# A change to a kernel

A Trainium2 kernel in raw Bass. Each change is traced through the code before it is run; then its result is given, and at the end why.

## The inputs

From the reference program:

~~~python
kernel_name = 'mk_vit_tower_cls_d2_tok_img1024_r4_776dd8'
~~~

The reference program's inputs, by name, type and shape:

~~~text
x: float32 [16, 3, 256, 256]
cls_tok: float32 [1, 1, 256]
L0_tok_learnable_weights: float32 [3]
L0_attn_Wq: float32 [256, 256]
L0_attn_Wk: float32 [256, 64]
L0_attn_Wv: float32 [256, 64]
L0_attn_Wo: float32 [256, 256]
L0_ffn_router_w: float32 [256, 4]
L0_ffn_router_b: float32 [4]
L0_ffn_w1: float32 [4, 256, 1024]
L0_ffn_w3: float32 [4, 256, 1024]
L0_ffn_w2: float32 [4, 1024, 256]
L1_attn_W_kqv: float32 [256, 768]
L1_attn_b_kqv: float32 [768]
L1_attn_W_proj: float32 [256, 256]
L1_attn_b_proj: float32 [256]
L1_attn_slopes: float32 [16]
L1_ffn_w_gate: float32 [1024, 256]
L1_ffn_w_up: float32 [1024, 256]
L1_ffn_w_down: float32 [256, 1024]
~~~

## The kernel

This version passes the check below. Parts that the changes do not touch are left out, as marked.

~~~python
from contextlib import ExitStack
import numpy as np
import concourse.bass as bass
from concourse import mybir
ALU = mybir.AluOpType
ACT = mybir.ActivationFunctionType
AX = mybir.AxisListType
F32 = mybir.dt.float32
F16 = mybir.dt.float16
BF16 = mybir.dt.bfloat16
P = 128
B, CH, HW = 16, 3, 256
D = HW
NT = 2 * B + 1
CLS = 2 * B
# ... lines 16 to 48 left out
def tokenizer(nc, H, x, cls_tok, learn, c16, c32, cw):
    with ExitStack() as ctx:
# ... lines 51 to 60 left out
        T3 = H[:, 0:12, :].rearrange("p (j c) w -> p j c w", c=2)
# ... lines 62 to 66 left out
        SUMS = s.sb("SUMS", [P, 3, 6], F32)
# ... lines 68 to 124 left out
        def _(pool):
# ... lines 126 to 129 left out
            def front(k, j):
# ... lines 131 to 136 left out
                pool.tensor_tensor(T3[:, j], S1[:, :, PAD - 1:PAD + HW - 1], S1[:, :, PAD:PAD + HW], ALU.add).then_inc(row3, 1)
# ... lines 138 to 151 left out
        def _(act):
# ... lines 153 to 165 left out
            def root(k, q, jj):
                act.wait_ge(e2, k + 1)
                nc.scalar.activation(GY2[:, q], GX2[:, q], ACT.Sqrt, accum_out=SUMS[:, 0, jj:jj + 1]).then_inc(edge, 1)
# ... lines 169 to 189 left out
        def _(pe):
# ... lines 191 to 197 left out
            def step(n, par, last):
                for c in range(CH):
# ... lines 200 to 215 left out
                    band(G[1], q, 0, lambda r: T3[:, j, r, :], True, True, C32).then_inc(full[1], 1)
# ... lines 217 to 223 left out
        def _(dve):
# ... lines 225 to 238 left out
            def back(k, j):
# ... lines 240 to 243 left out
                nc.vector.tensor_reduce(SUMS[:, 1, j:j + 1], G[2][q][:], AX.X, ALU.add, apply_absolute_value=True).then_inc(lp_sum, 1)
# ... lines 245 to 248 left out
            def finish(k, j):
                q = j % 2
                dve.wait_ge(devw, k + 1)
                nc.vector.tensor_tensor_reduce(out=DW[:, q], in0=DW[:, q], in1=DV[:, q], scale=1.0, scalar=0.0,
                                               op0=ALU.mult, op1=ALU.add, accum_out=SUMS[:, 2, j:j + 1]).then_inc(var, 1)
            for c in range(CH):
                front(c, c)
            def step(n, par, last):
# ... lines 257 to 265 left out
                nc.vector.tensor_scalar(SC1[:, 0:3], SUMS[:, 2, a], 0.58, None, ALU.mult).then_inc(score_part, 1)
                dve.wait_ge(score_part, n * 2 + 1)
                nc.vector.scalar_tensor_tensor(out=SC2[:, 0:3], in0=SUMS[:, 1, a], scalar=0.21, in1=SC1[:, 0:3],
                                               op0=ALU.mult, op1=ALU.add).then_inc(score_part, 1)
                dve.wait_ge(score_part, n * 2 + 2)
                nc.vector.scalar_tensor_tensor(out=SCORE[:, bass.ds(n * 3, 3)], in0=SUMS[:, 0, a], scalar=0.42, in1=SC2[:, 0:3],
# ... lines 272 to 291 left out
            nc.vector.memset(H[:, CLS, :], 0.0).then_inc(fused, 1)
            dve.wait_ge(fused, 3)
            nc.vector.tensor_copy(H[0:B, CLS, :], CLSROW[:])
# ... lines 295 to 332 left out
def normalize(nc, stage, H, XH, XL, ident):
    with ExitStack() as ctx:
# ... lines 335 to 341 left out
        turned = s.sem("turned")
# ... lines 343 to 349 left out
        def _(act):
            st.scalar(nc, act)
            def step(n, par, last):
                act.wait_ge(turned, CR + n + 1)
                nc.scalar.activation(XH[:, :, bass.ds(n * GC, GC)], TP[par][:, :, 0:GC], ACT.Copy).then_inc(high, 1)
            run_steps(act, step, GRPS)
        @block.tensor
        def _(pe):
            pe.sem_inc(turned, CR)
            pe.wait_ge(id_in, 16)
            def step(n, par, last):
                pe.wait_ge(norm, n + 1)
                pe.wait_ge(low, CR + n - 1)
                for t in range(GT):
                    for d in range(2):
                        mm = nc.tensor.transpose(TP[par][:, d, t * P:(t + 1) * P], XN[:, par, t, d * P:(d + 1) * P], ID[:])
                mm.then_inc(turned, 1)
            run_steps(pe, step, GRPS)
        @block.vector
        def _(dve):
            dve.sem_inc(low, CR)
            st.vector(nc, dve, H)
            def front(n, par):
                dve.wait_ge(turned, CR + n - 1)
                for t in range(GT):
                    i = n * GT + t
                    ins = nc.vector.tensor_scalar(XN[:, par, t], H[:, i, :], st.MEAN[:, bass.ds(i, 1)], st.RSTD[:, bass.ds(i, 1)], ALU.subtract, ALU.mult)
                ins.then_inc(norm, 1)
            front(0, 0)
            def step(n, par, last):
                if not last:
                    front(n + 1, 1 - par)
                dve.wait_ge(high, n + 1)
                nc.vector.tensor_tensor(XL[:, :, bass.ds(n * GC, GC)], TP[par][:, :, 0:GC], XH[:, :, bass.ds(n * GC, GC)], ALU.subtract).then_inc(low, 1)
            run_steps(dve, step, GRPS)
WS = 64.0
NH, HD = 16, 16
NPAIR = NH // 2
VW = 2 * HD
KEY = HW
SLOTS = 3
class Ring:
    def __init__(self, s, uses):
        self.tile = [s.ps(f"R{k}", [P, 2, 512]) for k in range(SLOTS)]
        self.full = [s.sem(f"slot_full{k}") for k in range(SLOTS)]
        self.free = [s.sem(f"slot_free{k}") for k in range(SLOTS)]
        self.uses = uses
        self.per = {k: [len(v[j::SLOTS]) for j in range(SLOTS)] for k, v in self.uses.items()}
    def at(self, when, n, name):
        i = self.uses[when].index(name)
        k = i % SLOTS
        kinds = list(self.uses)
        before = sum(self.per[x][k] for x in kinds[:min(kinds.index(when), 2)])
        if when in kinds[2:]:
            before = (min(n, B - 1) - 1 if isinstance(n, int) else n - 1) * self.per["each"][k] + before
        before = before + sum(self.per[x][k] for x in kinds[3:kinds.index(when)])
        return k, before + i // SLOTS
def attention(nc, stage, H, XH, XL, w, wo, sel_q, sel_k, msel, mselc, ident, blockdiag, rope=None, alibi=None):
    causal = alibi is not None
    NKV = 16 if causal else 4
    KP = NPAIR if causal else NKV
    KR = P if causal else NKV * HD
    KC = NKV * HD // KR
    NCOL = 3 * D if causal else 2 * D + 3 * NKV * HD
    if causal:
        CK, CQ, CV = 0, D, 2 * D
    else:
        CQ, CQT, CK = 0, D, 2 * D
        CKT, CV = CK + NKV * HD, CK + 2 * NKV * HD
    NV = NKV * HD
# ... lines 420 to 430 stand in the diff
        ring = Ring(s, {"first": ["QC"] + (["VC"] if causal else []) + ["SC"] + order(True, False, False),
                        "second": order(True, True, False), "each": order(True, True, True),
                        "last": order(False, True, True), "final": order(False, False, True) + ["YC"]})
        PO = s.ps("PO", [P, 4, KEY])
        OS = s.sb("OS", [P, 4, KEY], F32)
        RAW = s.sb("RAW", [P, 2, NCOL], F32)
        RAWO = s.sb("RAWO", [P, 2, D], F32)
        WH, WL = s.sb("WH", [P, 2, NCOL], F16), s.sb("WL", [P, 2, NCOL], F16)
        WOH, WOL = s.sb("WOH", [P, 2, D], F16), s.sb("WOL", [P, 2, D], F16)
        SELQ = s.sb("SELQ", [P, 2, 4, P], F16)
        SELK = s.sb("SELK", [KR, 2, 4, P], F16)
        MSELF = s.sb("MSELF", [P, NH, P], F32)
        MSEL = s.sb("MSEL", [P, NH, P], BF16)
        MSELC = s.sb("MSELC", [P, NH], BF16)
        MSELCF = s.sb("MSELCF", [P, NH], F32)
        ID = s.sb("ID", [P, P], F32)
        ONE1 = s.sb("ONE1", [P, 1], F32)
        MBD = s.sb("MBD", [NH, NH, VW], F32)
        MBDV = s.sb("MBDV", [NH, NH, HD], F32)
        R = s.sb("R", [P, 2, KEY], F32)
        RH, RL = s.sb("RH", [P, 2, KEY], F16), s.sb("RL", [P, 2, KEY], F16)
        RK = s.sb("RK", [KR, KC, KEY], F32)
        RKH, RKL = s.sb("RKH", [KR, KC, KEY], F16), s.sb("RKL", [KR, KC, KEY], F16)
        QS = s.sb("QS", [P, 2, NPAIR, KEY], F16)
        KS = s.sb("KS", [P, 2, KP, KEY], F16)
        V1 = s.sb("V1", [P, 2, 2, NKV, VW], F32)
        CB = s.sb("CB", [P, 2, B], F32)
        CBH, CBL = s.sb("CBH", [P, 2, B], F16), s.sb("CBL", [P, 2, B], F16)
        CK_, CKH, CKL = s.sb("CK", [KR, KC, B], F32), s.sb("CKH", [KR, KC, B], F16), s.sb("CKL", [KR, KC, B], F16)
        QSC = s.sb("QSC", [P, NPAIR, B], F16)
        KSC = s.sb("KSC", [P, KP, B], F16)
        QBA = s.sb("QBA", [P, B, P], F16)
        KBA = s.sb("KBA", [P, B, P], F16)
        QBD = s.sb("QBD", [P, 2, P], F16)
        KBD = s.sb("KBD", [P, 2, P], F16)
        KCO = s.sb("KCO", [P, 2, KP], F16)
        XCH, XCL = s.sb("XCH", [P, 2, 2, NH], F16), s.sb("XCL", [P, 2, 2, NH], F16)
        VT = s.sb("VT", [NH, NV], F32)
        VBD = s.sb("VBD", [NH, 2, NH, VW], F32)
        SCK = s.sb("SCK", [P, 2, NH], F32)
        MX = s.sb("MX", [P, 2, NH], F32)
        MR = s.sb("MR", [P, 2, NH], F32)
        MP = s.sb("MP", [P, 2, P], BF16)
        IDB = s.sb("IDB", [P, P], BF16)
        MT = s.sb("MT", [P, 2, KEY], BF16)
        PT = s.sb("PT", [P, 4, 2, 2 * KEY], F32)
        PC = s.sb("PC", [NH, 2, KEY], F32)
        PQ = s.sb("PQ", [NH, 2, KEY + 1], F32)
        NB = s.sb("NB", [NH, 2, 4], F32)
        PQT = s.sb("PQT", [P, 2, NH], F32)
        OM = s.sb("OM", [NH, NH, HD], F32)
        RD = s.sb("RD", [P, 2, NH], F32)
        ON = s.sb("ON", [P, 2, NH, HD], F32)
        OTH, OTL = s.sb("OTH", [P, 2, KEY], F16), s.sb("OTL", [P, 2, KEY], F16)
        OC = s.sb("OC", [P, 2, B], F32)
        OCH, OCL = s.sb("OCH", [P, 2, B], F16), s.sb("OCL", [P, 2, B], F16)
        consts = [(RAW[:], w.rearrange("(k p) f -> p k f", p=P)), (RAWO[:], wo.rearrange("(k p) f -> p k f", p=P)),
                  (SELQ[:], sel_q), (SELK[:], sel_k), (MSELF[:], msel), (MSELCF[:], mselc), (ID[:], ident), (MBD[:], blockdiag)]
        if causal:
            slopes, pos, rows, bkqv, bcols, bproj, masks = alibi
            SL = s.sb("SL", [P, NPAIR], F32)
            POS = s.sb("POS", [P, KEY + 1], F32)
            ROWS = s.sb("ROWS", [P, 3], F32)
            AF = s.sb("AF", [P, KEY + 1], F32)
# ... lines 495 to 504 left out
        else:
            TRIG = s.sb("TRIG", [P, 2, 2, KEY], F32)
            TRIGK = s.sb("TRIGK", [KR, 2, KEY], F32)
            T1, T2 = s.sb("T1", [P, 2, KEY], F32), s.sb("T2", [P, 2, KEY], F32)
# ... lines 509 to 560 left out
        def _(pool):
# ... lines 562 to 580 left out
            def front(m):
                if not causal:
                    pool.wait_ge(tq, 2 * m + 1)
                    pool.tensor_tensor(R[:], T1[:], T2[:], ALU.add).then_inc(r, 1)
# ... lines 585 to 607 left out
        def _(act):
            def filled(when, n, use):
                k, before = ring.at(when, n, use)
                act.wait_ge(ring.full[k], before + 1)
                return ring.tile[k], ring.free[k]
            act.wait_ge(c_in, NCONST)
            nc.scalar.activation(WH[:], RAW[:], ACT.Copy, scale=WS).then_inc(whigh, 1)
            nc.scalar.activation(WOH[:], RAWO[:], ACT.Copy, scale=WS).then_inc(whigh, 1)
            act.wait_ge(setup, 2)
            nc.scalar.activation(CBH[:], CB[:], ACT.Copy).then_inc(chigh, 1)
            nc.scalar.activation(CKH[:], CK_[:], ACT.Copy).then_inc(chigh, 1)
            def r_high(when, n, m, par):
                act.wait_ge(r, 2 * m + 1)
                nc.scalar.activation(RH[:], R[:], ACT.Copy).then_inc(rh, 1)
                act.wait_ge(r, 2 * m + 2)
                act.wait_ge(ks, CR + NK_USES * m)
                nc.scalar.activation(RKH[:], RK[:], ACT.Copy).then_inc(rh, 1)
            def values(when, n, m, par):
                if not causal:
                    slot, free = filled(when, n, "KV")
                    for c in range(2):
                        ins = nc.scalar.activation(V1[:, par, c, :, 0:HD], slot[:, 1, c * NV:(c + 1) * NV].rearrange("p (g d) -> p g d", d=HD),
                                                   ACT.Copy, scale=1.0 / WS)
                    ins.then_inc(v1, 1)
            def stack(when, n, m, par, a):
                slot, free = filled(when, n, f"QS{a}")
                out = QS[:, par, 4 * a:4 * a + 4, :].rearrange("p q t -> p (q t)")
                src = slot[:].rearrange("p a f -> p (a f)")
                if causal:
                    nc.scalar.activation(out, src, ACT.Identity, bias=ROWS[:, 2:3]).then_inc(qs, 1)
                else:
                    nc.scalar.activation(out, src, ACT.Copy).then_inc(qs, 1)
                act.wait_ge(qs, 2 * m + a + 1)
                act.sem_inc(free, 1)
            def cls_query(when, n, m, par):
                if not causal:
                    slot, free = filled(when, n, "CLS")
                    act.wait_ge(nb, 2 * m + 2)
                    nc.scalar.activation(PQ[:, par], slot[0:NH, 1, 0:KEY + 1], ACT.Exp, bias=NB[:, par, 1:2], scale=SCALE, accum_out=NB[:, par, 2:3]).then_inc(pq, 1)
                    act.wait_ge(pq, m + 1)
                    act.sem_inc(free, 1)
            def exp_cls(when, n, par):
                slot, free = filled(when, n, "STC")
                nc.scalar.activation(PC[:, par], slot[0:NH, 0, 0:KEY], ACT.Exp, scale=SCALE).then_inc(pc, 1)
                act.wait_ge(pc, n + 1)
                act.sem_inc(free, 1)
            def exp_pair(when, n, par, p):
                slot, free = filled(when, n, f"T{p}")
                act.wait_ge(pv, CR + NPAIR * n + p - 3)
                w_ = KEY + P if causal else 2 * KEY
                nc.scalar.activation(PT[:, p % 4, :, 0:w_], slot[:, :, 0:w_], ACT.Exp, scale=SCALE).then_inc(pt, 1)
                act.wait_ge(pt, NPAIR * n + p + 1)
                act.sem_inc(free, 1)
            def sums_out(when, n, par):
                act.wait_ge(pv, CR + NPAIR * n + NPAIR)
                if when != "second":
                    act.wait_ge(on, 2 * n)
                nc.scalar.activation(OS[:], PO[:], ACT.Copy).then_inc(pof, 1)
            def out_high(when, n, par):
                slot, free = filled(when, n, "OT")
                nc.scalar.activation(OTH[:], slot[:, 0].rearrange("p (c t) -> p c t", c=2), ACT.Copy).then_inc(oth, 1)
            def front(when, n, par):
                r_high(when, n, 0, par)
                values(when, n, 0, par)
                stack(when, n, 0, par, 0)
                stack(when, n, 0, par, 1)
                cls_query(when, n, 0, par)
            def step(when, n, par):
                f, b, t = parts(when)
                m, q = n + 1, 1 - par
                if b:
                    exp_cls(when, n, par)
                if f:
                    r_high(when, n, m, q)
                    values(when, n, m, q)
                if b:
                    exp_pair(when, n, par, 0)
                    exp_pair(when, n, par, 1)
                if f:
                    stack(when, n, m, q, 0)
                    stack(when, n, m, q, 1)
                if t:
                    out_high(when, n, q)
                if b:
                    exp_pair(when, n, par, 2)
                    exp_pair(when, n, par, 3)
                if f:
                    cls_query(when, n, m, q)
                if b:
                    for p in range(4, NPAIR):
                        exp_pair(when, n, par, p)
                    sums_out(when, n, par)
            front_back(act, front, step)
            act.wait_ge(och, 1)
            nc.scalar.activation(OCH[:], OC[:], ACT.Copy).then_inc(och, 1)
        @block.tensor
        def _(pe):
            for ahead in (pv,):
                pe.sem_inc(ahead, CR)
            def acquire(when, n, use):
                k, before = ring.at(when, n, use)
                if not (isinstance(before, int) and before == 0):
                    pe.wait_ge(ring.free[k], before)
                return ring.tile[k], ring.full[k]
            def three(out, pairs, rhs_first=False):
                n = 3 * len(pairs)
                i = 0
                for (ah, al), (bh, bl) in pairs:
                    for a, b in ((ah, bh), (ah, bl), (al, bh)):
                        mm = nc.tensor.matmul(out, a, b, start=(i == 0), stop=(i == n - 1), skip_group_check=True)
                        i += 1
                return mm
            def project(out, c, rows, cols):
                return three(out, [((WH[:, k, c:c + rows], WL[:, k, c:c + rows]), (XH[:, k, cols], XL[:, k, cols])) for k in range(2)])
            pe.wait_ge(wstep, 2)
            cls = slice(CLS * P, CLS * P + B)
            slot, full = acquire("first", 0, "QC")
            for c in range(2):
                project(slot[:, 0, c * B:(c + 1) * B], CQ + c * P, P, cls)
            for c in range(KC):
                mm = project(slot[0:KR, 1, c * B:(c + 1) * B], CK + c * KR, KR, cls)
            mm.then_inc(full, 1)
            if causal:
                slot, full = acquire("first", 0, "VC")
                for c in range(2):
                    mm = project(slot[:, 0, c * B:(c + 1) * B], CV + c * P, P, cls)
                mm.then_inc(full, 1)
            pe.wait_ge(zero, 11 if causal else 10)
            pe.wait_ge(setup, 4)
            slot, full = acquire("first", 0, "SC")
            def select(out, sel, hi, lo):
                nc.tensor.matmul(out, sel[0], hi, start=True, stop=False, skip_group_check=True)
                return nc.tensor.matmul(out, sel[1], lo, start=False, stop=True, skip_group_check=True)
            for p in range(NPAIR):
                select(slot[:, 0, p * B:(p + 1) * B], (SELQ[:, 0, p % 4], SELQ[:, 1, p % 4]), CBH[:, p // 4], CBL[:, p // 4])
            for p in range(KP):
                c = p // 4 if causal else 0
                mm = select(slot[:, 1, p * B:(p + 1) * B], (SELK[:, 0, p % 4], SELK[:, 1, p % 4]), CKH[:, c], CKL[:, c])
            mm.then_inc(full, 1)
            def proj(when, n, m, par):
                cols = bass.ds(m * KEY, KEY)
                slot, full = acquire(when, n, "PROJ")
                second, width, count = (CK, KR, KC) if causal else (CQT, P, 2)
# ... lines 751 to 755 left out
            def kv(when, n, m, par):
                cols = bass.ds(m * KEY, KEY)
                slot, full = acquire(when, n, "KV")
# ... lines 759 to 785 left out
            def cls_scores(when, n, m, par):
                pe.wait_ge(qs, 2 * m + 2)
                pe.wait_ge(ks, CR + NK_USES * m + NK_USES)
                slot, full = acquire(when, n, "CLS")
# ... lines 790 to 818 left out
            def turn_max(when, n, m, par):
                pe.wait_ge(small, 5 * m + 5)
                slot, full = acquire(when, n, "MAX")
                out = slot[:, 0, 0:P].bitcast(BF16)
                for c in range(2):
                    mm = nc.tensor.transpose(out[:, c * P:(c + 1) * P], MP[:, c], IDB[:])
                mm.then_inc(full, 1)
            def turned_cls(when, n, par):
                pe.wait_ge(mt, n + 1)
                slot, full = acquire(when, n, "STC")
                out = slot[0:NH, 0, 0:KEY]
                for p in range(NPAIR):
                    nc.tensor.matmul(out, KBD[:, par, NH * p:NH * (p + 1)], QS[:, par, p, :], start=(p == 0), stop=False, skip_group_check=True)
                nc.tensor.matmul(out, MSELC[:], MT[:, par], start=False, stop=True, skip_group_check=True).then_inc(full, 1)
            def turned(when, n, par, p):
                slot, full = acquire(when, n, f"T{p}")
                for i in range(2):
                    h = 2 * p + i
                    for c in range(2):
                        q0 = P if causal and c == 1 else 0
                        out = slot[:, i, c * KEY:c * KEY + KEY - q0]
                        nc.tensor.matmul(out, KS[half(h), par, kp(p), c * P:(c + 1) * P], QS[half(h), par, p, q0:KEY], start=True, stop=False, skip_group_check=True)
                        mm = nc.tensor.matmul(out, MSEL[half(h), h], MT[half(h), par, q0:KEY], start=False, stop=not causal, skip_group_check=True)
                        if causal:
                            mm = nc.tensor.matmul(slot[:, i, c * KEY:c * KEY + P], IDB[:], MK[:, 1], start=False, stop=True, skip_group_check=True)
                mm.then_inc(full, 1)
            def times_values(when, n, par, p):
                if p == 0:
                    pe.wait_ge(pc, n + 1)
                    pe.wait_ge(v1, n + 1)
                    pe.wait_ge(vbd, 2 * n + 2)
                    if not isinstance(n, int) or n:
                        pe.wait_ge(pof, n)
                    for i in range(4):
                        nc.tensor.matmul(PO[:, i], VBD[:, par, 4 * i:4 * i + 4].rearrange("p g d -> p (g d)"), PC[:, par], start=i % 2 == 0, stop=False, skip_group_check=True)
                pe.wait_ge(pt, NPAIR * n + p + 1)
                for u in range(2):
                    h = 2 * p + u
                    i, rows = h // 4, slice(h % 4 * VW, h % 4 * VW + VW)
                    for k in range(2):
                        q0 = P if causal and k == 1 else 0
                        mm = nc.tensor.matmul(PO[rows, i, q0:KEY], V1[:, par, k, h if causal else i], PT[:, p % 4, u, k * KEY:(k + 1) * KEY - q0],
                                              start=False, stop=p == NPAIR - 1 and k == 1, skip_group_check=True)
                mm.then_inc(pv, 1)
            def turn_sums(when, n, par):
                k = n - 1
                slot, full = acquire(when, n, "SUMS")
                pe.wait_ge(pof, k + 1)
                pe.sem_inc(order_, 1)
                for c in range(2):
                    for i in range(4):
                        mm = nc.tensor.transpose(slot[:, c, i * P:(i + 1) * P], OS[:, i, c * P:(c + 1) * P], ID[:])
                mm.then_inc(full, 1)
            def cls_probs(when, n, par):
                slot, full = acquire(when, n, "PQT")
                pe.wait_ge(pq, n + 1)
                pe.sem_inc(order_, 1)
                for k in range(2):
                    mm = nc.tensor.transpose(slot[:, 0, k * NH:(k + 1) * NH], PQ[:, par, k * P:(k + 1) * P], ID[0:NH, 0:NH])
                mm.then_inc(full, 1)
                pe.wait_ge(pqt, n + 1)
                slot, full = acquire(when, n, "OQ")
                for k in range(2):
                    mm = nc.tensor.matmul(slot[0:NH, 0, 0:NKV * VW], PQT[:, k], V1[:, par, k].rearrange("p g d -> p (g d)"), start=(k == 0), stop=(k == 1))
                mm.then_inc(full, 1)
            def turn_out(when, n, par):
                k = n - 1
                pe.wait_ge(on, 2 * k + 2)
                if not causal:
                    pe.wait_ge(om, 3 * k + 3)
                slot, full = acquire(when, n, "OT")
                for c in range(2):
                    for d in range(2):
                        mm = nc.tensor.transpose(slot[:, 0, d * KEY + c * P:d * KEY + (c + 1) * P], ON[:, c].rearrange("p h d -> p (h d)")[:, d * P:(d + 1) * P], ID[:])
                if not causal:
                    for d in range(2):
                        mm = nc.tensor.matmul(slot[:, 1, d:d + 1], OM[:].rearrange("p h d -> p (h d)")[:, d * P:(d + 1) * P], ONE1[0:NH], start=True, stop=True, skip_group_check=True)
                mm.then_inc(full, 1)
            def project_out(when, n, par):
                k = n - 1
                pe.wait_ge(otl, k + 1)
                slot, full = acquire(when, n, "Y")
                for c in range(2):
                    mm = three(slot[:, 0, c * D:(c + 1) * D], [((OTH[:, d, c * P:(c + 1) * P], OTL[:, d, c * P:(c + 1) * P]), (WOH[:, d], WOL[:, d])) for d in range(2)])
                mm.then_inc(full, 1)
            def front(when, n, par):
                proj(when, n, 0, par)
                kv(when, n, 0, par)
                query_stack(when, n, 0, par, 0)
                query_stack(when, n, 0, par, 1)
                for a in range(NK_USES):
                    key_stack(when, n, 0, par, a)
# ... lines 911 to 917 stand in the diff
                if f:
# ... lines 919 to 929 stand in the diff
                    query_stack(when, n, m, q, 0)
                    query_stack(when, n, m, q, 1)
                if t:
                    turn_out(when, n, q)
                if b:
                    turned(when, n, par, 2)
                    times_values(when, n, par, 1)
                if f:
                    for a in range(NK_USES):
                        key_stack(when, n, m, q, a)
                if b:
                    turned(when, n, par, 3)
                    times_values(when, n, par, 2)
                if t:
                    project_out(when, n, q)
                if f:
                    cls_scores(when, n, m, q)
                if b:
                    turned(when, n, par, 4)
                    times_values(when, n, par, 3)
                if f:
                    scores(when, n, m, q, S_USES[0])
                if b:
                    turned(when, n, par, 5)
                    times_values(when, n, par, 4)
                if f:
                    scores(when, n, m, q, S_USES[1])
                if b:
                    turned(when, n, par, 6)
                    times_values(when, n, par, 5)
                if f:
                    for u in S_USES[2:-3]:
                        scores(when, n, m, q, u)
                if b:
                    turned(when, n, par, 7)
                    times_values(when, n, par, 6)
                if f:
                    scores(when, n, m, q, S_USES[-3])
                if b:
                    times_values(when, n, par, 7)
                    if not causal:
                        cls_probs(when, n, par)
# ... lines 972 to 978 stand in the diff
            three(slot[0:B, 0, 0:D], [((OCH[:, d], OCL[:, d]), (WOH[:, d], WOL[:, d])) for d in range(2)]).then_inc(full, 1)
        @block.vector
        def _(dve):
            dve.sem_inc(ks, CR)
            def filled(when, n, use):
                k, before = ring.at(when, n, use)
                dve.wait_ge(ring.full[k], before + 1)
                return ring.tile[k], ring.free[k]
            steps = [0]
            def link(ins):
                steps[0] += 1
                ins.then_inc(setup, 1)
                dve.wait_ge(setup, steps[0])
            dve.wait_ge(whigh, 2)
            nc.vector.scalar_tensor_tensor(out=WL[:], in0=RAW[:], scalar=WS, in1=WH[:], op0=ALU.mult, op1=ALU.subtract).then_inc(wstep, 1)
            nc.vector.scalar_tensor_tensor(out=WOL[:], in0=RAWO[:], scalar=WS, in1=WOH[:], op0=ALU.mult, op1=ALU.subtract).then_inc(wstep, 1)
            nc.vector.tensor_scalar(MBDV[:], MBD[:, :, 0:HD], 1.0 if causal else 1.0 / WS, None, ALU.mult).then_inc(wstep, 1)
            dve.wait_ge(wstep, 3)
            slot, free = filled("first", 0, "QC")
            if causal:
                for c in range(2):
                    nc.vector.tensor_scalar(CB[:, c], slot[:, 0, c * B:(c + 1) * B], 1.0 / WS, BCOL[:, 1, c:c + 1], ALU.mult, ALU.add)
                    link(nc.vector.tensor_scalar(CK_[:, c], slot[:, 1, c * B:(c + 1) * B], 1.0 / WS, BCOL[:, 0, c:c + 1], ALU.mult, ALU.add))
            else:
                link(nc.vector.tensor_scalar(CB[:], slot[:, 0, 0:2 * B].rearrange("p (c b) -> p c b", c=2), 1.0 / WS, None, ALU.mult))
                link(nc.vector.tensor_scalar(CK_[:, 0], slot[0:KR, 1, 0:B], 1.0 / WS, None, ALU.mult))
            dve.sem_inc(free, 1)
            dve.wait_ge(chigh, 2)
            link(nc.vector.tensor_tensor(CBL[:], CB[:], CBH[:], ALU.subtract))
            link(nc.vector.tensor_tensor(CKL[:], CK_[:], CKH[:], ALU.subtract))
            if causal:
                slot, free = filled("first", 0, "VC")
                for c in range(2):
                    link(nc.vector.tensor_scalar(OC[:, c], slot[:, 0, c * B:(c + 1) * B], 1.0 / WS, BCOL[:, 2, c:c + 1], ALU.mult, ALU.add))
                dve.sem_inc(free, 1)
                dve.wait_ge(slope_in, 64)
                for p in range(NPAIR):
                    link(nc.vector.tensor_scalar(AF[:], POS[:], SL[:, p:p + 1], None, ALU.mult))
                    link(nc.vector.tensor_copy(AH[:], AF[:]))
                    link(nc.vector.tensor_tensor(AL[:], AF[:], AH[:], ALU.subtract))
                    link(nc.vector.tensor_scalar(AL[:], AL[:], ROWS[:, 1:2], None, ALU.mult))
                    link(nc.vector.scalar_tensor_tensor(out=AUG[:, p], in0=AH[:], scalar=ROWS[:, 0:1], in1=AL[:], op0=ALU.mult, op1=ALU.add))
            slot, free = filled("first", 0, "SC")
            qsc = slot[:, 0, 0:NPAIR * B].rearrange("p (q b) -> p q b", b=B)
            ksc = slot[:, 1, 0:KP * B].rearrange("p (q b) -> p q b", b=B)
            if causal:
                link(nc.vector.tensor_tensor(KSC[:], ksc, AUG[:, :, KEY:KEY + 1].broadcast_to([P, NPAIR, B]), ALU.add))
            else:
                link(nc.vector.tensor_copy(QSC[:], qsc))
                link(nc.vector.tensor_copy(KSC[:], ksc))
            dve.sem_inc(free, 1)
            dve.wait_ge(zero, 5)
            for par in range(2):
                rows = slice(64 * par, 64 * par + 64)
                if causal:
                    link(nc.vector.tensor_copy(KBA[rows, :, par::18], KSC[rows].rearrange("p q b -> p b q")))
                else:
                    link(nc.vector.tensor_copy(QBA[rows, :, par::18], QSC[rows].rearrange("p q b -> p b q")))
                    for i in range(2):
                        link(nc.vector.tensor_copy(KBA[rows, :, par + 18 * i::36], KSC[rows].rearrange("p q b -> p b q")))
            def columns(m, par):
                nc.vector.tensor_scalar(KBD[:, par], KBA[:, m], 1.0, None, ALU.mult)
                if not causal:
                    nc.vector.tensor_scalar(QBD[:, par], QBA[:, m], 1.0, None, ALU.mult)
                    nc.vector.tensor_scalar(KCO[:, par], KSC[:, :, m], 1.0, None, ALU.mult)
                col = bass.ds(m + CLS * P, 1)
                nc.vector.tensor_scalar(XCH[:, par], XH[:, :, col].broadcast_to([P, 2, NH]), 1.0, None, ALU.mult)
                nc.vector.tensor_scalar(XCL[:, par], XL[:, :, col].broadcast_to([P, 2, NH]), 1.0, None, ALU.mult).then_inc(bd, 1)
            def rotate(when, n, m, par):
                slot, free = filled(when, n, "PROJ")
# ... lines 1049 to 1061 left out
                nc.vector.tensor_tensor(T1[:].rearrange("p c t -> p (c t)"), slot[:, 0], TRIG[:, 0].rearrange("p c t -> p (c t)"), ALU.mult)
                nc.vector.tensor_tensor(T2[:].rearrange("p c t -> p (c t)"), slot[:, 1], TRIG[:, 1].rearrange("p c t -> p (c t)"), ALU.mult).then_inc(tq, 1)
                dve.wait_ge(tq, 2 * m + 1)
                dve.sem_inc(free, 1)
            def values(when, n, m, par):
                slot, free = filled(when, n, "KV")
# ... lines 1068 to 1095 left out
            def cls_max(when, n, m, par):
                slot, free = filled(when, n, "CLS")
# ... lines 1098 to 1106 left out
            def score_max(when, n, m, par, use):
# ... lines 1108 to 1115 left out
                dve.wait_ge(smax, len(S_USES) * m + S_USES.index(use) + 1)
# ... lines 1117 to 1122 left out
                nc.vector.tensor_tensor(MX[:], MX[:], SCK[:], ALU.max).then_inc(small, 1)
                dve.wait_ge(small, 5 * m + 1)
                nc.vector.tensor_copy(part(0), twice(MX)).then_inc(small, 1)
                dve.wait_ge(small, 5 * m + 2)
                nc.vector.tensor_tensor(MR[:], MX[:], part(0)[:, :, 0], ALU.subtract).then_inc(small, 1)
                dve.wait_ge(small, 5 * m + 3)
                nc.vector.tensor_copy(part(1), twice(MR)).then_inc(small, 1)
                dve.wait_ge(small, 5 * m + 4)
                nc.vector.tensor_tensor(part(2), twice(MR), part(1), ALU.subtract).then_inc(small, 1)
            def copy_max(when, n, m, par):
                slot, free = filled(when, n, "MAX")
                nc.vector.tensor_copy(MT[:, par], slot[:, 0, 0:P].bitcast(BF16)).then_inc(mt, 1)
                dve.wait_ge(mt, m + 1)
                dve.sem_inc(free, 1)
            def normal(when, n, par):
                k = n - 1
                slot, free = filled(when, n, "SUMS")
                for c in range(2):
                    sums = slot[:, c].rearrange("p (h d) -> p h d", d=VW)
                    nc.vector.reciprocal(RD[:, c], sums[:, :, HD]).then_inc(po, 1)
                for c in range(2):
                    sums = slot[:, c].rearrange("p (h d) -> p h d", d=VW)
                    dve.wait_ge(po, 2 * k + c + 1)
                    nc.vector.tensor_tensor(ON[:, c], sums[:, :, 0:HD], RD[:, c].rearrange("p (h a) -> p h a", a=1).broadcast_to([P, NH, HD]), ALU.mult).then_inc(on, 1)
                dve.wait_ge(on, 2 * k + 2)
                dve.sem_inc(free, 1)
            def cls_out(when, n, par):
                slot, free = filled(when, n, "PQT")
                nc.vector.tensor_copy(PQT[:], slot[:, 0, 0:2 * NH].rearrange("p (k h) -> p k h", k=2)).then_inc(pqt, 1)
                dve.wait_ge(pqt, n + 1)
                dve.sem_inc(free, 1)
                slot, free = filled(when, n, "OQ")
                nc.vector.reciprocal(NB[:, par, 3:4], NB[:, par, 2:3])
                o = slot[0:NH, 0, 0:NKV * VW].rearrange("p (g a d) -> p g a d", a=1, d=VW)[:, :, :, 0:HD].broadcast_to([NH, 4, 4, HD])
                nc.vector.tensor_tensor(OM[:].rearrange("p (g a) d -> p g a d", a=4), o, MBD[:, :, 0:HD].rearrange("p (g a) d -> p g a d", a=4), ALU.mult).then_inc(om, 1)
                dve.wait_ge(om, 3 * n + 1)
                dve.sem_inc(free, 1)
                nc.vector.scalar_tensor_tensor(out=OM[:], in0=VBD[:, par, :, 0:HD], scalar=PQ[:, par, KEY:KEY + 1], in1=OM[:], op0=ALU.mult, op1=ALU.add).then_inc(om, 1)
                dve.wait_ge(om, 3 * n + 2)
                nc.vector.tensor_scalar(OM[:], OM[:], NB[:, par, 3:4], None, ALU.mult).then_inc(om, 1)
            def out_low(when, n, par):
                k = n - 1
                slot, free = filled(when, n, "OT")
                dve.wait_ge(oth, k + 1)
                nc.vector.tensor_tensor(OTL[:], slot[:, 0].rearrange("p (c t) -> p c t", c=2), OTH[:], ALU.subtract).then_inc(otl, 1)
                if not causal:
                    nc.vector.tensor_scalar(OC[:, :, bass.ds(k, 1)], slot[:, 1, 0:2].rearrange("p (c a) -> p c a", a=1), 1.0, None, ALU.mult).then_inc(occ, 1)
                    dve.wait_ge(occ, k + 1)
                dve.wait_ge(otl, k + 1)
                dve.sem_inc(free, 1)
            def add_out(when, n, par):
                k = n - 1
                slot, free = filled(when, n, "Y")
                two = bass.ds(k * 2, 2)
                nc.vector.scalar_tensor_tensor(out=H[:, two, :].rearrange("p c d -> p (c d)"), in0=slot[:, 0], scalar=1.0 / WS, in1=H[:, two, :].rearrange("p c d -> p (c d)"), op0=ALU.mult, op1=ALU.add).then_inc(added, 1)
                dve.wait_ge(added, k + 1)
                dve.sem_inc(free, 1)
            def front(when, n, par):
                columns(0, par)
                rotate(when, n, 0, par)
                values(when, n, 0, par)
                for a in range(NK_USES):
                    key_stack(when, n, 0, par, a)
                cls_max(when, n, 0, par)
# ... lines 1187 to 1193 stand in the diff
                f, b, t = parts(when)
                m, q = n + 1, 1 - par
                if f:
# ... lines 1197 to 1202 stand in the diff
                if f:
                    for a in range(NK_USES):
                        key_stack(when, n, m, q, a)
                if t:
                    add_out(when, n, q)
                if f:
                    cls_max(when, n, m, q)
                    for u in S_USES[:-2]:
                        score_max(when, n, m, q, u)
                if b and not causal:
                    cls_out(when, n, par)
                if f:
# ... lines 1215 to 1221 stand in the diff
            nc.vector.tensor_tensor(OCL[:], OC[:], OCH[:], ALU.subtract).then_inc(och, 1)
            slot, free = filled("final", B, "YC")
            nc.vector.scalar_tensor_tensor(out=H[0:B, CLS, :], in0=slot[0:B, 0, 0:D], scalar=1.0 / WS, in1=H[0:B, CLS, :], op0=ALU.mult, op1=ALU.add).then_inc(added, 1)
E4, F = 4, 1024
FC = F // P
def experts(nc, H, XH, XL, router_w, router_b, w1, w3, w2):
    with ExitStack() as ctx:
        s = Scope(nc, ctx, "moe")
        RAW = s.sb("RAW", [P, 2, 2048], F32)
        W1H, W1L, W3H, W3L = (s.sb(n, [P, 2, 2, F], F16) for n in ("W1H", "W1L", "W3H", "W3L"))
        W2H, W2L = (s.sb(n, [P, 2, FC, D], F16) for n in ("W2H", "W2L"))
        SG = s.sb("SG", [P, 2, GC], F32)
        GF = s.sb("GF", [P, 2, GC], F32)
        GH = s.sb("GH", [P, 2, FC, GC], F16)
        GL = s.sb("GL", [P, 2, FC, GC], F16)
        RW = s.sb("RW", [P, 2, E4], F32)
        RWH = s.sb("RWH", [P, 2, E4], F16)
        RWL = s.sb("RWL", [P, 2, E4], F16)
        RB = s.sb("RB", [P, E4], F32)
        LG = s.sb("LG", [P, NT, E4], F32)
        PR = s.sb("PR", [P, NT, E4], F32)
        RK = s.sb("RK", [P, NT, E4], F32)
        GE = s.sb("GE", [P, NT], F32)
        RD = s.sb("RD", [P, NT], F32)
        GATE = s.sb("GATE", [P, NT, E4], F32)
        P1 = [s.ps(f"P1{k}", [P, 512]) for k in range(2)]
        P3 = [s.ps(f"P3{k}", [P, 512]) for k in range(2)]
        PY = [s.ps(f"PY{k}", [P, 512]) for k in range(3)]
        PR_ = s.ps("PL", [P, 512])
        r_in = s.sem("router_in")
        raw_in = [s.sem("raw_in0"), s.sem("raw_in1")]
        wh = s.sem("weights_high")
        wl = s.sem("weights_low")
        rh = s.sem("router_step")
        rl = s.sem("router_logits")
        rex = s.sem("router_exp")
        gated = s.sem("gate_step")
        h1 = s.sem("h1_full")
        h3 = s.sem("h3_full")
        act1 = s.sem("silu_ready")
        prod = s.sem("product_ready")
        gh = s.sem("product_high")
        gl = s.sem("product_low")
        yf = s.sem("y_full")
        yd = s.sem("y_added")
        NM = 3 * E4
        block = s.block()
        def source(m):
            e, kind = m // 3, m % 3
            if kind < 2:
                return (w1, w3)[kind][e].rearrange("(k p) f -> p k f", p=P)
            return w2[e].rearrange("(k p) f -> p k f", p=P)
        def halves(m):
            e, kind = m // 3, m % 3
            hi, lo = ((W1H, W1L), (W3H, W3L), (W2H, W2L))[kind]
            return (a[:, e % 2].rearrange("p k f -> p (k f)") for a in (hi, lo))
        @block.sync
        def _(sp):
            sp.dma_start(RW[:], router_w.rearrange("(k p) e -> p k e", p=P)).then_inc(r_in, 16)
            sp.dma_start(RB[:], router_b.rearrange("(a e) -> a e", a=1).broadcast_to([P, E4])).then_inc(r_in, 16)
            for m in range(NM):
                if m >= 2:
                    sp.wait_ge(wl, m - 1)
                sp.dma_start(RAW[:, m % 2], source(m)).then_inc(raw_in[m % 2], 16)
# ... lines 1286 to 1632 left out
def vit_tower(nc, x, cls_tok, learn, c16, c32, cw, w_at0, wo_at0, sel_q, sel_k0, sel_k1, msel, mselc, blockdiag, trig_q, trig_k,
              w_at1, b_at1, b_cols, wo_at1, bo_at1, slopes, positions, bias_rows, masks, ident, router_w, router_b, w1, w3, w2, wg, wu, wd, out):
    with ExitStack() as ctx:
        H = ctx.enter_context(nc.sbuf_tensor("H", [P, NT, D], F32))
# ... lines 1637 to 1649 left out
def store(nc, H, out):
    with ExitStack() as ctx:
# ... lines 1652 to 1655 left out
        def _(sp):
            sp.dma_start(out[:, 0, :], H[0:B, CLS, :]).then_inc(out_done, 16)
# ... lines 1658 to 1706 left out
    for par in range(2):
# ... lines 1708 to 1716 left out
def kernel(**inputs):
# ... lines 1718 to 1721 left out
    given.update({k: np.ascontiguousarray(np.asarray(inputs[v]).T) for k, v in _TURNED.items()})
# ... lines 1723 to 1726 left out
    given["slopes"] = np.ascontiguousarray(np.asarray(inputs["L1_attn_slopes"]).reshape(NPAIR, 2).T)
# ... lines 1728 to 1734 left out
~~~

## The check

Each version is built for the chip and then run in the instruction-level simulator with its race detector on. The run must end, and the outputs must be finite and agree with the reference within bounds. A version can fail by a data race, a semaphore race, a deadlock, NaN or inf, wrong values, a read of memory that it has not written, or a refusal by the build. The simulator fills memory that was never written with NaN and refuses most reads of bytes that still belong to an earlier tile.

## Change 1, to the kernel above

~~~diff
--- before.py
+++ after.py
@@ -420,11 +420,11 @@
     SCALE = 0.25 if causal else 1.0 / 16.0
     S_USES = ["S0", "S1", "S4", "S5", "S6", "S7"] if causal else [f"S{i}" for i in range(8)]
     def order(front, back, tail):
-        names = ["PROJ", "KV", "STC", "T0", "SUMS", "T1", "QS0", "QS1", "OT", "T2", "KS0"] + (["KS1"] if causal else []) + ["T3", "Y", "CLS"]
+        names = ["PROJ", "KV", "MAX", "SUMS", "STC", "T0", "T1", "QS0", "QS1", "OT", "T2", "KS0"] + (["KS1"] if causal else []) + ["T3", "Y", "CLS"]
         names += ["T4", S_USES[0], "T5", S_USES[1], "T6"] + S_USES[2:-3] + ["T7", S_USES[-3]]
-        names += ([] if causal else ["PQT", "OQ"]) + [S_USES[-2], S_USES[-1], "MAX"]
+        names += ([] if causal else ["PQT", "OQ"]) + [S_USES[-2], S_USES[-1]]
         is_tail = lambda u: u in ("SUMS", "OT", "Y")
-        is_back = lambda u: u[0] == "T" or u in ("STC", "PQT", "OQ")
+        is_back = lambda u: u[0] == "T" or u in ("MAX", "STC", "PQT", "OQ")
         return [u for u in names if (tail if is_tail(u) else back if is_back(u) else front)]
     with ExitStack() as ctx:
         s = Scope(nc, ctx, stage)
@@ -911,7 +911,6 @@
                 cls_scores(when, n, 0, par)
                 for u in S_USES:
                     scores(when, n, 0, par, u)
-                turn_max(when, n, 0, par)
             def step(when, n, par):
                 f, b, t = parts(when)
                 m, q = n + 1, 1 - par
@@ -919,11 +918,12 @@
                     proj(when, n, m, q)
                     kv(when, n, m, q)
                 if b:
-                    turned_cls(when, n, par)
-                    turned(when, n, par, 0)
+                    turn_max(when, n, n, par)
                 if t:
                     turn_sums(when, n, q)
                 if b:
+                    turned_cls(when, n, par)
+                    turned(when, n, par, 0)
                     turned(when, n, par, 1)
                     times_values(when, n, par, 0)
                 if f:
@@ -972,7 +972,6 @@
                 if f:
                     scores(when, n, m, q, S_USES[-2])
                     scores(when, n, m, q, S_USES[-1])
-                    turn_max(when, n, m, q)
             front_back(pe, front, step)
             pe.wait_ge(och, 3)
             slot, full = acquire("final", B, "YC")
@@ -1187,7 +1186,6 @@
                 for u in S_USES:
                     score_max(when, n, 0, par, u)
                 split_max(0)
-                copy_max(when, n, 0, par)
                 if causal:
                     dve.wait_ge(hb, NT)
             def step(when, n, par):
@@ -1197,6 +1195,8 @@
                     columns(m, q)
                     rotate(when, n, m, q)
                     values(when, n, m, q)
+                if b:
+                    copy_max(when, n, n, par)
                 if t:
                     normal(when, n, q)
                     out_low(when, n, q)
@@ -1215,7 +1215,6 @@
                     for u in S_USES[-2:]:
                         score_max(when, n, m, q, u)
                     split_max(m)
-                    copy_max(when, n, m, q)
             front_back(dve, front, step)
             dve.sem_inc(och, 1)
             dve.wait_ge(och, 2)
~~~

### Trace

1. The diff, hunk by hunk.
   - `order`: "MAX" moves from the end of the use list to just after "KV". "SUMS" moves ahead of "STC" and "T0". "MAX" becomes a back use. This alters every slot index of the ring tiles R0 to R2 and the `slot_full`/`slot_free` counts.
   - PE front: `turn_max(..., 0, ...)` is removed.
   - PE step: `turn_max(when, n, n, par)` comes before `turn_sums`, and `turned_cls` and `turned(..., 0)` come after it. MP, IDB, the MAX slot, OS, KBD and MT are touched.
   - PE step end: `turn_max(m)` is removed.
   - DVE front: `copy_max(0)` is removed.
   - DVE step: `copy_max(when, n, n, par)` is added after `values(m)` and before `normal`. It touches MT[:, par] and `mt`.
   - DVE step end: `copy_max(m)` is removed.
   - The scalar engine's program order is unchanged.

2. Does the use list match PE issue order? In "each", the non-causal list starts PROJ 0, KV 1, MAX 2, SUMS 3, STC 4, T0 5, T1 6, QS0 7, QS1 8, OT 9. PE issues proj, kv, turn_max, turn_sums, turned_cls, turned 0, turned 1, times_values 0, the two query stacks and turn_out. They agree. In "second" SUMS drops out, giving PROJ 0, KV 1, MAX 2, STC 3, T0 4, T1 5. "first" has no MAX, and the front issues none. "final" has SUMS, OT, Y, YC. The lists are consistent with PE.

3. Are the MAX counts right? `turn_max` with m = n waits `small >= 5n+5`, which `split_max(n)` supplies in the previous step or in front. For n = 0 that is 5. `copy_max` waits `mt >= n+1` after its own increment, so the counts stay 1, 2, 3 up to 16. `turned_cls` waits `mt >= n+1`, after this step's `turn_max` on PE. The numbers close.

4. Can MP be overwritten before the transpose reads it? MP has one copy. The next `split_max(m)` follows `copy_max(n)` on DVE, and that waits for MAX full, which the last transpose increments. MP is therefore read before it is rewritten. MT[:, par] is rewritten two steps later. The intervening step's `copy_max` waits for a MAX full that comes after the older step's MT-reading matmuls on PE, and matmuls complete in program order, as the Trainium skill's TensorE page states. This closes.

5. Who releases the KV slot? On ACT, non-causal `values` takes `slot, free = filled(when, n, "KV")`, reads `slot[:, 1, ...]` into V1 and ends with `ins.then_inc(v1, 1)`. ACT never increments this `free`. Pool cannot access PSUM. DVE's `values` also takes `slot, free = filled(when, n, "KV")`, but its remaining lines are left out.
   The printed code still constrains the release. Before the change, in "second", the list was PROJ 0, KV 1, STC 2, T0 3, T1 4, so T1 rewrote KV's slot. The matmuls of T1 wait only for `free` of that slot, and nothing else in the printed path orders them after ACT `values(m)`. A passing version with no race must release KV only after ACT's V1 reads have finished, which means after `v1 >= m+1`.

6. Is ACT able to reach `values(m)`? The ACT step begins `if b: exp_cls(when, n, par)`, and only then `r_high(m)` and `values(m)`. `exp_cls` waits for STC full. The V1 reads of m = n+1 thus stand behind STC of image n. Before the change STC occupied slot 2 and needed only MT, which the previous step had already produced.

7. Which slot does STC take in "each"? Index 4 gives 4 % 3 = 1, with 4 // 3 = 1 earlier use in this kind. KV is index 1, also slot 1. `acquire` for STC waits `free[1] >= base + 1`, which is the release of this step's KV. By step 5 that needs ACT `values(m)`, and by step 6 ACT waits for STC full first. The chain runs PE STC acquire, KV release, ACT `values(m)`, ACT `exp_cls(n)`, STC full, and back to PE STC. No other engine can break it. Every non-causal "each" step would stop here.

8. Is it met even earlier, in "second" (n = 0, m = 1)? STC is index 3, slot 0, and takes PROJ's slot. `rotate` releases that with `dve.wait_ge(tq, 2 * m + 1)` and `dve.sem_inc(free, 1)`, so the slot itself is available. `turned_cls` also waits `mt >= 1`. That comes from `copy_max(0)`, now behind DVE `values(1)`.
   If DVE `values(1)` performs the release using its local `free`, as its signature suggests, it must wait for `v1 >= 2` there. ACT supplies that only after `exp_cls(0)`. The cycle is DVE `values(1)`, ACT `values(1)`, ACT `exp_cls(0)`, PE `turned_cls(0)`, `mt`, DVE `copy_max(0)` behind `values(1)`. The exact release line is left out, so this earlier stop is very likely, while step 7 holds regardless of where the release stands.

9. Does the SUMS move introduce anything else? `turn_sums` waits `pof >= k+1 = n`, from `sums_out` at the end of ACT's previous step, with no dependence on the current `exp_cls`. SUMS at index 3 is in PROJ's slot 0, released by `rotate`. MAX at index 2 in slot 2 starts from a slot that the previous kind's consumers release. No additional fault appears there. In "last" the list is MAX 0, SUMS 1, STC 2, T0 3, with no KV, so the cycle is absent, but it is not reached.

10. Are new operands legal? The transpose of MP with IDB into a bf16 view and the `tensor_copy` to MT are unchanged instructions that only moved. No tile or semaphore was added, so neither space nor the build is affected.

11. The forecast is a hang. The non-causal attention stage stops because STC now depends on work that ACT performs only after STC: by `copy_max` standing behind DVE `values` in the second step, and on the slot indices alone in the first "each" step. Nothing produces wrong data before that.

Verdict before the run: it deadlocks (chance of passing: 4 in 100).

### Result

The version deadlocked.

~~~text
DeadlockException: Deadlock detected!
simulate(): machine quiescent with 6 timeline(s) still parked — deadlock:
  Core 0: DVE waits for ACT, ACT waits for PE, PE waits for DVE.
  The program has branches, so an instruction said to be still to come may never run.
  Core 0: DVE is stuck at I-4136 (EventSemaphore, just before kernel.py:1081): at0_values_ready (Sem158) is 1 and must be >= 2. ACT I-1925 (Activation, kernel.py:629) would add 1, but comes 6 instructions after I-1915, where ACT is stuck; 2 more instructions would add to it.
  Core 0: ACT is stuck at I-1915 (Activation, kernel.py:651): at0_slot_full0 (Sem137) is 7 and must be >= 8. PE I-2618 (Matmult, kernel.py:832) would add 1, but comes 9 instructions after I-2609, where PE is stuck; 34 more instructions would add to it.
  Core 0: PE is stuck at I-2609 (EventSemaphore, just before kernel.py:831): at0_max_turned (Sem164) is 0 and must be >= 1. DVE I-4142 (TensorCopy, kernel.py:1133) would add 1, but comes 3 instructions after I-4136, where DVE is stuck; 3 more instructions would add to it.
  Core 0: SP is stuck at I-4723 (EventSemaphore, just before kernel.py:48): barrier_Pool_Activation_PE_DVE_SP_release (Sem97) is 0 and must be >= 1. PL I-4726 (EventSemaphore) would add 4, but comes 9 instructions after I-1876, where PL is stuck; 13 more instructions would add to it.
  ... the rest is left out
~~~

## Trying a fix

Step 8 found this stop: `at0_values_ready` 1 of 2 is DVE's wait, `at0_slot_full0` 7 of 8 ACT's, `at0_max_turned` 0 of 1 PE's. Step 7 found its slot-1 successor. ACT must serve image m before `exp_cls(n)`; swapping there cures both.

~~~diff
--- before.py
+++ after.py
@@ -676,10 +676,9 @@
                 f, b, t = parts(when)
                 m, q = n + 1, 1 - par
-                if b:
-                    exp_cls(when, n, par)
                 if f:
                     r_high(when, n, m, q)
                     values(when, n, m, q)
                 if b:
+                    exp_cls(when, n, par)
                     exp_pair(when, n, par, 0)
                     exp_pair(when, n, par, 1)
~~~

`values(m)` can raise `v1` before STC exists, so DVE can reach `copy_max(n)` and release KV. The earlier V1 write still waits for KV full, which follows the older PE reads; RH and RKH keep their `r`, `qs` and `ks` guards. Ring indices and counts stay unchanged. The remaining risk is a left-out Pool or DVE wait that relied on `exp_cls` coming first, in either attention stage. Chance of passing: 87 in 100.

The patched version passed the check.

The run confirms that the reordering removes both stops, with MAX and SUMS still where the change put them; the patched version was not run on a chip. The patch cures the fault. It gives up `exp_cls` running ahead of `r_high` and `values` on ACT. Moving `copy_max` above `values(m)` on DVE would answer only the reported stop, not step 7's. The check met no left-out wait that relied on the old order.

## Why change 1 failed

The deciding rule is in the code and the message: an engine reaches a later increment only after its earlier waits are met. Before the change, `copy_max` ran in the DVE front or at the end of the previous step, so MT was ready early, and STC did not take KV's slot. A chip would hang too: the waits are unsatisfiable, which the Trainium skill's page on debugging hangs lists as a cause of kernel hangs.

The trace in hindsight. The forecast was right, and step 8 decided it: its cycle is the one reported. Step 5 inferred that KV is released only after the V1 copy, and step 8 that DVE `values` waits for that copy, both from left-out lines; the message settles this for step 8, with DVE stuck on `at0_values_ready`. The release line itself is not printed, so step 7 still rests on step 5's inference. Step 1 overstates: not every slot index changes, since PROJ and KV keep slots 0 and 1, and the uses that remain in "first" and "final" keep theirs. The count of `at0_slot_full0` agrees with step 8's slot 0 for STC. The second cycle, of step 7, was not reached by the failing run, since the stop came in "second". The patched version keeps that slot assignment but not the cycle, because ACT `values` there precedes `exp_cls`.

To carry over. When a producer is moved later in one engine's step, or a use takes another slot, list the waits it now stands behind, the slot's release included, and follow each through the other engines' program order, checking that none needs that producer's own result.
